# A change to a kernel

A Trainium2 kernel in raw Bass. Each change is traced through the code before it is run; then its result is given, and at the end why.

## The inputs

From the reference program:

~~~python
kernel_name = 'mk_decoder_preln_d1_seqx_r8_9339b6'
~~~

The reference program's inputs, by name, type and shape:

~~~text
x: float32 [16, 256, 128]
ctx_768: float32 [16, 1601, 96]
L0_attn_w_q: float32 [128, 128]
L0_attn_b_q: float32 [128]
L0_attn_w_k: float32 [128, 128]
L0_attn_b_k: float32 [128]
L0_attn_w_v: float32 [128, 128]
L0_attn_b_v: float32 [128]
L0_attn_w_out: float32 [128, 128]
L0_attn_b_out: float32 [128]
L0_xattn_Wq: float32 [128, 1024]
L0_xattn_Wk: float32 [96, 1024]
L0_xattn_Wv: float32 [96, 1024]
L0_xattn_Wo: float32 [1024, 128]
L0_xattn_bo: float32 [128]
L0_ffn_attention_mask: float32 [4, 1, 512, 512]
L0_ffn_position_ids: int32 [4, 512]
L0_ffn_router_w: float32 [128, 1]
L0_ffn_router_b: float32 [1]
L0_ffn_wq: float32 [128, 128]
L0_ffn_wk: float32 [128, 128]
L0_ffn_wv: float32 [128, 128]
L0_ffn_wo: float32 [128, 128]
L0_ffn_w1: float32 [128, 512]
L0_ffn_w2: float32 [512, 128]
L0_ffn_ln1: float32 [128]
L0_ffn_ln2: float32 [128]
~~~

## The kernel

This version passes the check below. Parts that the changes do not touch are left out, as marked.

~~~python
from collections import namedtuple
from contextlib import ExitStack
import numpy as np
import concourse.bass as bass
from concourse import mybir
F32 = mybir.dt.float32
BF16 = mybir.dt.bfloat16
F16 = mybir.dt.float16
I32 = mybir.dt.int32
ALU = mybir.AluOpType
ACT = mybir.ActivationFunctionType
AX_X = mybir.AxisListType.X
AX_XY = mybir.AxisListType.XY
P = 128
B, S, D = 16, 256, 128
T = S // P
NC, DC = 1601, 96
H, DH = 16, 64
KT = 13
KP = -(-NC // KT)
KFULL = NC - (KP - 1) * KT
EVEN_ROWS = KP // 16 * 16
HP = H // 2
QD = 4
MC = H * DC // P
QC = MC // QD
W2 = 2 * S
TILES = HP * KT
TOTAL = B * TILES
LAST_PAIRS = TOTAL // 2 - 4
F = 512
FH, FD = 16, 8
CAP = S // 8
NSEL = CAP - 1
MB, MS = 4, 512
NG = B // 4
LN_EPS, RMS_EPS = 1e-5, 1e-6
ROPE_BASE = 10000.0
PRING = 10
ERING = 12
AV_LAG = 8
ROUND_LAG = 2
LO_LAG = 4
NQ = 4
NKEY = KT * KP // NQ
EARLY = 4
SA_SCALE = float(D) ** -0.5
TURN = (6.28125, 0.00193500518798828125, 3.0199159819560e-07)
MAGIC = 1.5 * 2.0 ** 23
REST = 2.0 ** -6
KEEP = 1.0 - REST
SHIFT = 6
EXPONENT = 0x7F800000
SHIFT_ROW = 4096.0
LEAST = -3.0e38
PI = 3.1415925
Step = namedtuple("Step", "kind a i")
def self_attention(b):
    return [(k, b) for k in ("ln_stats0", "ln0", "sa_t", "sa_qk", "sa_v", "sa_s", "sa_turn", "sa_o",
                             "ln_stats1", "sa_n2", "sa_f")]
def chosen(gq):
    kinds = ((1, "c_gather"), (0, "c_rs1"), (0, "c_ra1"), (1, "c_turn"), (1, "c_qkm"), (0, "c_rope"), (1, "c_val"),
             (1, "c_tqk"), (0, "c_keys"), (1, "c_sc"), (1, "c_texp"), (0, "c_den"), (1, "c_att"), (1, "c_tatt"),
             (1, "c_po"), (0, "c_rs2"), (0, "c_ra2"), (1, "c_thid"), (1, "c_up"), (1, "c_down"))
    return [(u, (k, gq)) for u, k in kinds] + [(1, ("c_scat", gq, b4)) for b4 in range(4)]
SA_PLACES = (4, 6, 8, 10, 30, 32, 56)
SEL_PLACE = 34
TURN_PLACES = (58, 60, 62, 64)
SIGMA_PLACE = 71
CHOSEN_PLACES = (82, 84, 86, 88, 90, 97)
Q_LEAD, MAX_LEAD, ROW_LEAD = 38, 35, 9
FIRST_HEADS = ((2, 4, 0, 6, 8), (4, 8, 7, 19, 20), (8, 12, 20, 40, 43), (12, 16, 43, 66, 69))
def beside_plan():
    at = {}
    for gq in range(NG - 1):
        places = iter([TILES * b + k for b in range(4 * gq + 4, 4 * gq + 8) for k in CHOSEN_PLACES])
        n = 0
        for uses_bank, step in chosen(gq):
            n = next(p for p in places if p > n) if uses_bank else n + 1
            at.setdefault(n // TILES, []).append((n % TILES, step))
    return at
def transposes_of(b):
    return [("ctx_t", b, part, t0, min(t0 + 7, KT)) for part in range(2) for t0 in (0, 7)]
def context_of(b):
    return [(k, b, x) for k in ("ctx_hi", "ctx_lo") for x in range(2)]
def spread(steps, first, last):
    return [(first + k * (last - first + 1) // len(steps), step) for k, step in enumerate(steps)]
def maximum(n, ht):
    return [("diff", n, ht), ("base", n, ht), ("fold", n, ht)]
def ahead(n):
    if n == 0:
        todo = [(max(KT * hp - Q_LEAD, 5 * hp - 5), ("q", n, hp)) for hp in range(2, HP)]
        groups = FIRST_HEADS
    else:
        todo = [(KT * hp - Q_LEAD, ("q", n, hp)) for hp in range(HP)]
# ... lines 96 to 102 left out
def plan(b, beside):
    n = b + 1
    todo = [(k, step) for k, step in ahead(b) if k >= 0]
    if b >= 1:
        after = AV_LAG + KT + 5
# ... lines 108 to 110 left out
    if b == 0:
        todo += [(k, ("gm", q, part)) for k, (q, part) in enumerate(((0, 2), (0, 3), (1, 2), (1, 3)))]
# ... lines 113 to 131 left out
    turns = transposes_of(0)
# ... lines 133 to 139 left out
    groups, todo = beside_plan(), []
# ... lines 141 to 159 left out
        done = n - AV_LAG - (KT - 1)
        if done >= 2 and (done - 2) % KT == 0:
            out.append(("norm", (done - 2) // KT))
        for late, step in ((1, ("turn_u", 0)), (3, ("turn_u", 1)), (5, ("proj",))):
# ... lines 164 to 176 left out
SPARE = {
    "sa_t": "sa_xT", "sa_qk": "sa_k", "sa_v": "sa_vp", "sa_s": "sa_ex", "sa_turn": "sa_exT", "sa_o": "sa_x1",
    "sa_f": "x2_lo", "wvo": "crow", "ctx_t": "ct", "q": "q_lo", "placemax": "pm_hi", "turn_u": "ut", "proj": "pj_x",
# ... lines 180 to 185 left out
    def __init__(self, eng):
        self.eng, self.seen = eng, {}
    def wait_ge(self, sem, value):
        if self.seen.get(id(sem), 0) < value:
            self.eng.wait_ge(sem, value)
            self.seen[id(sem)] = value
def build(nc, a, out):
    with ExitStack() as ctx:
        def sb(name, shape, dt=F32, until=ctx):
            return until.enter_context(nc.sbuf_tensor(name, shape, dt))
        sems = {}
        def sg(name):
            if name not in sems:
                sems[name] = ctx.enter_context(nc.semaphore(name))
            return sems[name]
        pe, act, dve, pool, sp = nc.tensor, nc.scalar, nc.vector, nc.gpsimd, nc.sync
        PS = ctx.enter_context(nc.psum_tensor("PS", [P, 8, 512], F32))
        ident = sb("ident", [P, P])
# ... lines 204 to 213 left out
        wvo = sb("wvo", [P, P])
        cols = sb("cols", [P, 3])
        xbo = sb("xbo", [P, P])
        crow = sb("crow", [P, P])
# ... lines 218 to 226 left out
        posi = sb("posi", [P, MB, T], I32)
        msk = sb("msk", [P, MB, T, S])
        X = sb("X", [P, B * T, D])
        XW = D + 1 + FD
        X3 = sb("X3", [P, 4, T, XW])
        GT = sb("GT", [P, 4, T, CAP])
        stats = sb("stats", [P, 3, T, 6])
        mv = sb("mv", [P, 3, T, 2])
        rstd = sb("rstd", [P, 3, T])
        junk = sb("junk", [P, 8, S], BF16)
        cnt = sb("cnt", [P, 2, 3, T])
        wraw = sb("wraw", [P, 2, T])
        keep = sb("keep", [P, 2, T])
        rank = sb("rank", [P, 2, T])
        posf = sb("posf", [P, MB * T])
        ang = sb("ang", [P, MB * T, FD // 2])
        turns = sb("turns", [P, MB * T, FD // 2])
        trig = sb("trig", [P, MB, T, 2, FD // 2])
        XS = sb("XS", [P, XW])
# ... lines 246 to 248 left out
        ss = sb("ss", [P, 2])
# ... lines 250 to 252 left out
        QK = sb("QK", [P, 2, FH, 2, FD // 2])
        QR = sb("QR", [P, 2, FH, 2, FD // 2])
        rt = sb("rt", [P, 2, 2 * FH, FD // 2])
        fqkT = sb("fqkT", [P, 2, P])
        VX = sb("VX", [P, 4, FH // 4, 32])
        KX = sb("KX", [P, 4, FH, CAP])
        SC = sb("SC", [P, FH, CAP])
        fmx = sb("fmx", [P, FH])
        fden = sb("fden", [P, FH])
        ON = sb("ON", [P, FH, FD])
        oT = sb("oT", [P, P])
        XA = sb("XA", [P, D])
        hn2T = sb("hn2T", [P, P])
        GTt = sb("GTt", [P, T, 4 * CAP])
        spread_keys = KX[:, :, :, :].rearrange("p b h k -> p b (h k)")
        HT = spread_keys[:, 0, :].rearrange("p (f n) -> p f n", n=P)
        eT = spread_keys[:, 1, :].rearrange("p (h q) -> p h q", q=P)
        hn4 = spread_keys[:, 2, :].rearrange("p (b r k) -> p b r k", b=4, r=4)
        GS = spread_keys[:, 3, 0:T * P].rearrange("p (t q) -> p t q", q=P)
        X2T = sb("X2T", [P, 2, 2, S], BF16)
        G = sb("G", [P, 2, H, DC], BF16)
        M = sb("M", [P, MC, D])
        rden_u = sb("rden_u", [P, 2, 4])
# ... lines 276 to 280 left out
        AH = sb("AH", [DC + 1, H * S], F16)
        AL = sb("AL", [DC, H * S], F16)
        KD = [sb(f"KD{i}", [DC, 2 * NKEY], F16) for i in range(2)]
# ... lines 284 to 286 left out
        sigma = sb("sigma", [P, 4])
        u_scale = sb("u_scale", [P, 4])
        U = [sb(f"U{i}", [P, 4, DC + 1]) for i in range(2)]
        Un = [sb(f"Un{i}", [P, T, 4, DC]) for i in range(2)]
        UT = sb("UT", [P, T, QC, P])
# ... lines 292 to 299 left out
        den = sb("den", [P, T])
        rden = sb("rden", [P, T])
# ... lines 302 to 312 left out
        PF = sb("PF", [KP, PRING, W2])
        EH = sb("EH", [KP, ERING, W2], F16)
        EL = sb("EL", [KP, ERING, W2], F16)
# ... lines 316 to 320 left out
        GM_BANKS = ((2, 3, 6, 6), (4, 5, 6, 6))
        HEAD_BANKS = (7, 6, 0, 1)
        TAIL_BANKS = (0, 1, 2, 3, 4, 6, 7)
        LAST_TURN = ("turn_u", B - 1, QD - 1, 1)
        LAST_SUMS = B * HP - 1
        G2 = G[:, :, :, :].rearrange("p w (j e) c -> p w e j c", e=2)
        M_CHUNKS = [of for m in range(HP // 2)
                    for of in (((2 * m, 0),), ((2 * m, P), (2 * m + 1, -64)), ((2 * m + 1, 64),))]
        CONST_IDENT, CONST_TURNS, CONST_ALL = 5, 12, 28
        HALVES = (slice(0, 7), slice(7, KT))
        BUSY = {("sa_t", 0): 8, ("sa_qk", 0): 1, ("sa_turn", 0): 3, ("sa_o", 0): 2,
# ... lines 332 to 344 left out
        M_PLACED = {}
# ... lines 346 to 349 left out
        def rounded(p):
            if p >= LAST_PAIRS:
                return sg("eh_act"), p - LAST_PAIRS + LAST_PAIRS // 4 + 1
            return (sg("eh_act"), p // 4 + 1) if p % 4 == 0 else (sg("eh_dve"), p // 4 * 3 + p % 4)
        def lowered(p):
            return (sg("lo_dve"), p - LAST_PAIRS + 1) if p >= LAST_PAIRS else (sg("lo_pool"), p + 1)
        def bank_of(s):
            k = spare_place[(s.kind, *s.a)]
            if k < head_upto:
                return HEAD_BANKS[k % 4]
            if (s.kind, *s.a) == LAST_TURN:
                return 2
            return 7 if k < tail_from else TAIL_BANKS[(k - tail_from) % 7]
        def left(s):
            return sg(SPARE[s.kind]), s.i * (T if s.kind == "sel_row" else 1)
        def last_of_head(bank):
            return left([s for k, s in enumerate(spare[:head_upto]) if HEAD_BANKS[k % 4] == bank][-1])
        def freed(s):
            k = spare_place[(s.kind, *s.a)]
            if k == head_upto:
                return last_of_head(7)
            if (s.kind, *s.a) == LAST_TURN:
                return sg("relu"), len(fold_of)
            before = k - 4 if k < head_upto else k - 1 if k < tail_from else k - 7
            if before < 0 or tail_from <= k < tail_from + 6:
                return None
            if k == tail_from + 6:
                before = tail_from - 1
            return left(spare[before])
        def base_bank(b, ht):
            return 4 if b == 0 and ht < 2 * T and ht % 2 else 0
        fold_of = {s.a: s.i for s in order if s.kind == "fold"}
        def tensor_program():
            w = Waits(pe)
            def bank_free(s):
                k = spare_place[(s.kind, *s.a)]
                if tail_from <= k < tail_from + 6:
                    w.wait_ge(sg("un_last"), 1)
                    w.wait_ge(sg("relu"), len(fold_of))
                    w.wait_ge(sg("fold"), len(fold_of))
                    w.wait_ge(sg("ex"), TOTAL)
                elif freed(s):
                    w.wait_ge(*freed(s))
                return bank_of(s)
            w.wait_ge(sg("const"), CONST_IDENT)
            wide = identb[:, :].rearrange("p (o c) -> p o c", o=1).to_broadcast([P, 4, P])
            def keep_busy(*step):
                bank = 6 if step == ("placemax", 0, 0, 2) else 5
                for _ in range(BUSY.get(step, 0)):
                    pe.matmul(PS[:, bank, :], identb[:, :], wide, start=True, stop=True)
            for s in order:
# ... lines 401 to 473 left out
                elif k == "proj":
                    b, qd = s.a
                    last = (b, qd) == (B - 1, QD - 1)
                    w.wait_ge(sg("ut"), T * i - 1)
                    kb = bank_of(s) if last else bank_free(s)
                    w.wait_ge(sg("m_done"), 2 * (qd // 2 + 1))
                    for t in range(T):
                        if t == T - 1:
                            w.wait_ge(sg("ut_last" if last else "ut"), 1 if last else T * i)
                        for c in range(QC):
                            m = pe.matmul(PS[:, kb, t * D:(t + 1) * D], UT[:, t, c, :], M[:, qd * QC + c, :],
                                          start=(c == 0), stop=(c == QC - 1))
# ... lines 486 to 512 left out
                elif k == "sigma":
                    w.wait_ge(sg("cmx"), i)
                    kb = bank_free(s)
                    pe.transpose(PS[:, kb, 0:KP], cmx[:, :].to_broadcast([KP, P]),
                                 ident[0:KP, 0:KP]).then_inc(sg("sg_mm"), 1)
                elif k == "sa_t":
                    w.wait_ge(sg("xn"), i)
# ... lines 520 to 711 left out
        def scalar_program():
# ... lines 713 to 720 left out
            for s in order:
# ... lines 722 to 755 left out
                elif k == "turn_u" and (k, *s.a) != LAST_TURN:
                    b, qd, t = s.a
                    w.wait_ge(sg("ut_mm"), i)
                    w.wait_ge(sg("pj_mm"), b * QD + qd)
                    act.activation(UT[:, t, :, :], PS[:, bank_of(s), 0:QC * P].rearrange("p (c q) -> p c q", q=P),
                                   ACT.Copy, scale=u_scale[:, b % 4:b % 4 + 1]).then_inc(sg("ut"), 1)
# ... lines 762 to 829 left out
                elif k == "gm" and s.a[1] < 2:
# ... lines 831 to 833 left out
                    act.activation(G2[:, 0, even, 4 * q:4 * q + 4, :], g, ACT.Copy,
                                   scale=DH ** -0.5).then_inc(sg("g_hi"), 1)
                elif k == "trig":
                    w.wait_ge(sg("trig_step"), 12)
# ... lines 838 to 875 left out
        def vector_program():
            w = Waits(dve)
            dve.memset(wvd[:, :, :], 0.0).then_inc(sg("wvd_zero"), 1)
            def normalize(which, b, dst_of, done):
                w.wait_ge(sg(f"ln_rstd{which}"), b + 1)
                for t in range(T):
                    m = dve.tensor_scalar(dst_of(t), X[:, T * b + t, :], mv[:, which, t, 0:1],
                                          rstd[:, which, t:t + 1], ALU.subtract, ALU.mult)
                m.then_inc(sg(done), 1)
            for s in order:
                k, i = s.kind, s.i
# ... lines 887 to 925 left out
                elif k == "norm" and s.a[0] == LAST_SUMS:
# ... lines 927 to 930 left out
                    dve.reciprocal(rden_u[:, x % 2, :], sums[:, :, DC]).then_inc(sg("ur_last"), 1)
                    w.wait_ge(sg("ur_last"), 1)
                    w.wait_ge(sg("ut_mm"), T * (B * QD - 2))
                    dve.tensor_tensor(
                        Un[1][:, :, 2:4, :].rearrange("p t h c -> p h t c"),
# ... lines 936 to 938 left out
                elif k == "norm":
                    x, = s.a
                    w.wait_ge(sg("u"), x + 1)
                    if x >= 2:
                        w.wait_ge(sg("un"), x - 1)
                    dve.reciprocal(rden_u[:, x % 2, :], U[x % 2][:, :, DC]).then_inc(sg("u_r"), 1)
                elif (k, *s.a) == LAST_TURN:
                    b, qd, t = s.a
                    w.wait_ge(sg("ut_mm"), i)
                    w.wait_ge(sg("pj_mm"), b * QD + qd)
                    dve.tensor_scalar(UT[:, t, :, :], PS[:, bank_of(s), 0:QC * P].rearrange("p (c q) -> p c q", q=P),
                                      u_scale[:, b % 4:b % 4 + 1], None, ALU.mult).then_inc(sg("ut_last"), 1)
                elif k == "proj":
                    b, qd = s.a
                    w.wait_ge(sg("pj_mm"), i)
                    w.wait_ge(sg("bo_added"), b + 1)
                    w.wait_ge(sg("pj_x"), i - 1)
                    dve.tensor_tensor(X[:, T * b:T * b + T, :], PS[:, bank_of(s), 0:T * D].rearrange("p (t d) -> p t d", d=D),
                                      X[:, T * b:T * b + T, :], ALU.add).then_inc(sg("pj_x"), 1)
                elif k == "ctx_scale" and s.a[0] == 0:
                    w.wait_ge(sg("sigma"), 1)
                    dve.tensor_scalar(Cf[:, :, :], Cf[:, :, :], sigma[0:KP, 0:1], None,
                                      ALU.mult).then_inc(sg("c_scaled"), 1)
# ... lines 962 to 966 left out
                elif k == "sigma":
# ... lines 968 to 970 left out
                    w.wait_ge(sg("sg_mm"), i)
                    dve.tensor_reduce(e, PS[:, bank_of(s), 0:KP], AX_X, ALU.max).then_inc(sg("sg_max"), 1)
                    w.wait_ge(sg("sg_max"), i)
                    dve.tensor_scalar(e, e, 2.0 ** -60, None, ALU.max).then_inc(sg("sg_step"), 1)
                    w.wait_ge(sg("sg_step"), 3 * i - 2)
                    dve.tensor_scalar(e.bitcast(I32), e.bitcast(I32), EXPONENT, None, ALU.bitwise_and).then_inc(sg("sg_step"), 1)
                    w.wait_ge(sg("sg_step"), 3 * i - 1)
                    dve.tensor_scalar(inverse.bitcast(I32), e.bitcast(I32), -1.0, float((254 + SHIFT + 6) << 23), ALU.mult,
                                      ALU.add).then_inc(sg("sg_step"), 1)
                    w.wait_ge(sg("sg_step"), 3 * i)
                    dve.tensor_scalar(u_scale[:, j:j + 1], top[:, j:j + 1], 2.0 ** -SHIFT, None,
                                      ALU.mult).then_inc(sg("sigma"), 1)
                elif k == "ctx_lo":
                    b, x = s.a
# ... lines 985 to 991 left out
                elif k in ("ln_stats0", "ln_stats1", "ln_stats2"):
# ... lines 993 to 1004 left out
                    m.then_inc(sg(f"ln_stats{which}"), 1)
                    w.wait_ge(sg(f"ln_stats{which}"), i)
                    for t in range(T):
                        m = dve.bn_aggr(mv[:, which, t, :], stats[:, which, t, :])
                    m.then_inc(sg(f"ln_mv{which}"), 1)
                elif k == "ln0":
                    b, = s.a
# ... lines 1012 to 1023 left out
                elif k == "sa_o":
                    b, = s.a
                    w.wait_ge(sg("sa_ex"), i)
                    dve.reciprocal(rden[:, :], den[:, :]).then_inc(sg("sa_rden"), 1)
                    w.wait_ge(sg("sa_o_mm"), i)
                    w.wait_ge(sg("sa_xc"), i)
                    w.wait_ge(sg("sa_rden"), i)
# ... lines 1031 to 1050 left out
                    dve.tensor_tensor(crow[:, :], PS[:, bank_of(s), P:2 * P], brow[:, :], ALU.add).then_inc(sg("crow"), 1)
                elif k == "gm":
# ... lines 1053 to 1061 left out
                    else:
                        w.wait_ge(sg("m_mm"), 2 * q + even + 1)
                        c0 = (2 * q + even) * QC
                        dve.tensor_copy(M[:, c0:c0 + QC, :], PS[:, bank, 0:QC * P].rearrange(
                            "p (c d) -> p c d", d=P)).then_inc(sg("m_done"), 1)
                elif k == "trig":
                    n, f = MB * T, FD // 2
                    step = 0
                    w.wait_ge(sg("in_pos"), 16)
                    w.wait_ge(sg("const"), CONST_TURNS)
                    dve.tensor_copy(posf[:, :], posi[:, :, :].rearrange("p b t -> p (b t)")).then_inc(sg("trig_step"), 1)
                    w.wait_ge(sg("trig_step"), 1)
                    dve.tensor_tensor(ang[:, :, :], posf[:, :].rearrange("p (n o) -> p n o", o=1).to_broadcast([P, n, f]),
                                      inv_freq[:, :].rearrange("p (o f) -> p o f", o=1).to_broadcast([P, n, f]),
                                      ALU.mult).then_inc(sg("trig_step"), 1)
                    w.wait_ge(sg("trig_step"), 2)
                    dve.tensor_scalar(turns[:, :, :], ang[:, :, :], float(1 / (2 * np.pi)), MAGIC, ALU.mult,
                                      ALU.add).then_inc(sg("trig_step"), 1)
                    w.wait_ge(sg("trig_step"), 3)
                    dve.tensor_scalar(turns[:, :, :], turns[:, :, :], -MAGIC, None, ALU.add).then_inc(sg("trig_step"), 1)
                    for j, part in enumerate(TURN):
                        w.wait_ge(sg("trig_step"), 4 + j)
                        dve.scalar_tensor_tensor(out=ang[:, :, :], in0=turns[:, :, :], scalar=-part, in1=ang[:, :, :],
                                                 op0=ALU.mult, op1=ALU.add).then_inc(sg("trig_step"), 1)
                    tr = trig[:, :, :, :, :].rearrange("p b t w f -> p (b t) w f")
                    w.wait_ge(sg("trig_step"), 7)
                    dve.tensor_scalar(tr[:, :, 0, :], ang[:, :, :], float(np.pi / 2), None,
                                      ALU.add).then_inc(sg("trig_step"), 1)
                    w.wait_ge(sg("trig_step"), 8)
                    dve.tensor_scalar(turns[:, :, :], tr[:, :, 0, :], PI, -2 * np.pi, ALU.is_gt,
                                      ALU.mult).then_inc(sg("trig_step"), 1)
                    w.wait_ge(sg("trig_step"), 9)
                    dve.tensor_tensor(tr[:, :, 0, :], tr[:, :, 0, :], turns[:, :, :], ALU.add).then_inc(sg("trig_step"), 1)
                    w.wait_ge(sg("trig_step"), 10)
                    dve.tensor_scalar(tr[:, :, 0, :], tr[:, :, 0, :], -PI, PI, ALU.max, ALU.min).then_inc(sg("trig_step"), 1)
                    dve.tensor_scalar(tr[:, :, 1, :], ang[:, :, :], -PI, PI, ALU.max, ALU.min).then_inc(sg("trig_step"), 1)
                elif k == "sel_w":
# ... lines 1099 to 1110 left out
                    m.then_inc(sg("wraw"), 1)
                    w.wait_ge(sg("wraw"), i)
# ... lines 1113 to 1129 left out
                elif k == "sel_rank":
# ... lines 1131 to 1134 left out
                    dve.tensor_scalar(keep[:, j, :], cnt[:, j, 1, :], NSEL + 0.5, None,
                                      ALU.is_gt).then_inc(sg("sel_keep"), 1)
                    w.wait_ge(sg("sel_keep"), i)
# ... lines 1138 to 1172 left out
                elif k == "c_rope":
# ... lines 1174 to 1182 left out
                    dve.tensor_tensor(rt[:, 1, :, :], src[:, :, 0, :], si, ALU.mult).then_inc(sg("c_rt"), 1)
                    w.wait_ge(sg("c_rt"), i)
                    dve.tensor_tensor(dst[:, :, 0, :], dst[:, :, 0, :], rt[:, 0, :, :], ALU.subtract)
                    dve.tensor_tensor(dst[:, :, 1, :], dst[:, :, 1, :], rt[:, 1, :, :], ALU.add).then_inc(sg("c_rope"), 1)
                elif k == "c_val":
                    w.wait_ge(sg("cv_mm"), i)
# ... lines 1189 to 1200 left out
                elif k == "c_sc":
                    w.wait_ge(sg("csc_mm"), i)
                    w.wait_ge(sg("const"), CONST_ALL)
                    dve.scalar_tensor_tensor(
# ... lines 1205 to 1207 left out
                        in1=msel[:, 0:NSEL].rearrange("p (o k) -> p o k", o=1).to_broadcast([P, FH, NSEL]),
                        op0=ALU.mult, op1=ALU.add).then_inc(sg("c_sc0"), 1)
                    w.wait_ge(sg("c_sc0"), i)
                    dve.tensor_reduce(fmx[:, :], SC[:, :, 0:NSEL], AX_X, ALU.max).then_inc(sg("c_fmx"), 1)
                    w.wait_ge(sg("c_fmx"), i)
# ... lines 1213 to 1215 left out
                elif k == "c_den":
                    w.wait_ge(sg("c_exp"), i)
                    dve.tensor_reduce(fden[:, :], SC[:, :, 0:NSEL], AX_X, ALU.add).then_inc(sg("c_d0"), 1)
                    w.wait_ge(sg("c_d0"), i)
                    dve.reciprocal(fden[:, :], fden[:, :]).then_inc(sg("c_den"), 1)
                elif k == "c_att":
                    w.wait_ge(sg("cat_mm"), i)
# ... lines 1223 to 1245 left out
        def pool_program():
            w = Waits(pool)
            made = 0
            def const(*made_now):
                nonlocal made
                for ins in made_now:
                    made += 1
                    ins.then_inc(sg("const"), 1)
            def const_ready():
                w.wait_ge(sg("const"), made)
            def rsqrt(dst, var, n, scale, eps, eps_done, done, i):
                pool.tensor_scalar(dst, var, scale, eps, ALU.mult, ALU.add).then_inc(sg(eps_done), 1)
                w.wait_ge(sg(eps_done), i)
                pool.tensor_tensor(dst, dst, minus_half[:, 0:n], ALU.pow).then_inc(sg(done), 1)
            for t in (ident, identb):
                const(pool.memset(t[:, :], 0.0))
# ... lines 1262 to 1268 left out
            for s in order:
# ... lines 1270 to 1302 left out
                elif k in ("ln_stats0", "ln_stats1", "ln_stats2"):
                    which = int(k[-1])
                    w.wait_ge(sg(f"ln_mv{which}"), i)
                    rsqrt(rstd[:, which, :], mv[:, which, :, 1], T, 1.0, LN_EPS, f"ln_eps{which}", f"ln_rstd{which}", i)
                elif k == "lo" and s.a[0] < LAST_PAIRS:
# ... lines 1308 to 1347 left out
                elif k in ("c_rs1", "c_rs2"):
                    n = int(k[-1])
                    w.wait_ge(sg(f"c_ss{n}"), i)
                    rsqrt(ss[:, n - 1:n], ss[:, n - 1:n], 1, 1.0 / D, RMS_EPS, f"c_eps{n}", f"c_rms{n}", i)
# ... lines 1352 to 1357 left out
            def row(name):
                return a[name].rearrange("(o n) -> o n", o=1).to_broadcast([P, a[name].shape[0]])
            def load_x(b):
                sp.dma_start(X4[:, b, :, :], x_dram[:, b, :, :]).then_inc(sg(f"in_x{min(b, 2)}"), 16)
            def load_context(b):
                c, upto = a["ctx_768"], (KP - 1) * KT
                if b >= 1:
                    w.wait_ge(sg("c_split"), 2 * b)
                whole = c[b, 0:upto, :].rearrange("(p t) d -> p t d", t=KT)
                for ps in (slice(0, EVEN_ROWS), slice(EVEN_ROWS, KP - 1)):
                    sp.dma_start(Cf[ps, :, :], whole[ps, :, :]).then_inc(sg("in_ctx"), 16)
                sp.dma_start(Cf[KP - 1:KP, 0:KFULL, :],
                             c[b, upto:NC, :].rearrange("(o t) d -> o t d", o=1)).then_inc(sg("in_ctx"), 16)
                sp.dma_start(Cf[KP - 1:KP, KFULL:KT, :],
                             c[b, NC - (KT - KFULL):NC, :].rearrange("(o t) d -> o t d", o=1)).then_inc(sg("in_ctx"), 16)
# ... lines 1373 to 1429 left out
_NAMES = {
# ... lines 1431 to 1437 left out
_TRANSPOSED = {
# ... lines 1439 to 1441 left out
def kernel(**inputs):
# ... lines 1443 to 1446 left out
    for names, flip in ((_NAMES, False), (_TRANSPOSED, True)):
        for name, source in names.items():
# ... lines 1449 to 1451 left out
            aps[name] = nc.dram_tensor(f"in_{name}", v.shape, mybir.dt.from_np(v.dtype), kind="ExternalInput").ap()
    out = nc.dram_tensor("out_x", (B, S, D), F32, kind="ExternalOutput").ap()
# ... lines 1454 to 1457 left out
~~~

## The check

Each version is built for the chip and then run in the instruction-level simulator with its race detector on. The run must end, and the outputs must be finite and agree with the reference within bounds. A version can fail by a data race, a semaphore race, a deadlock, NaN or inf, wrong values, a read of memory that it has not written, or a refusal by the build. The simulator fills memory that was never written with NaN and refuses most reads of bytes that still belong to an earlier tile. The race detector takes semaphore waits and drains, with what follows from them, as order. Queue order serves between TensorE's matmuls and transposes, except in the row-tile case below; on another engine it does not order a compute instruction's write after an earlier compute instruction's read, whatever the distance. It also counts as data races, when nothing orders them, two engines on one PSUM bank and 32-partition quadrant, reads included; two matmuls from different row tiles of one tiling mode into one bank and quadrant; and two Pool instructions in which different Q7 cores both read or both write the same 16 partitions, the cores being counted from each operand's start partition. A wait on an engine's compute instruction covers its earlier compute instructions. Most reads of SBUF or PSUM bytes last written under another tensor's name are refused, padding included.

## Change 1, to the kernel above

~~~diff
--- before.py
+++ after.py
@@ -109,6 +109,7 @@
                  (SEL_PLACE + 1, ("sel_count", b - 1, 0)), (SEL_PLACE + 3, ("sel_count", b - 1, 1)),
                  (SEL_PLACE + 10, ("sel_rank", b - 1))]
     if b == 0:
+        todo += [(5, ("mtop",))] + [(10 + 4 * qd, ("msplit", qd)) for qd in range(QD)]
         todo += [(k, ("gm", q, part)) for k, (q, part) in enumerate(((0, 2), (0, 3), (1, 2), (1, 3)))]
         todo += [(9, ("ln_stats0", 1)), (12, ("ln0", 1))]
         todo += [(10 + 4 * x, ("load_x", x)) for x in range(2, B)] + [(72, ("load_rest",))]
@@ -176,7 +177,7 @@
     return steps
 SPARE = {
     "sa_t": "sa_xT", "sa_qk": "sa_k", "sa_v": "sa_vp", "sa_s": "sa_ex", "sa_turn": "sa_exT", "sa_o": "sa_x1",
-    "sa_f": "x2_lo", "wvo": "crow", "ctx_t": "ct", "q": "q_lo", "placemax": "pm_hi", "turn_u": "ut", "proj": "pj_x",
+    "sa_f": "x2_lo", "wvo": "crow", "ctx_t": "ct", "q": "q_lo", "placemax": "pm_hi", "turn_u": "ut_lo", "mtop": "mt_max", "proj": "pj_x",
     "sigma": "sg_max",
     "sel_row": "sel_cnt", "c_gather": "cg_mr", "c_turn": "c_mrT", "c_qkm": "c_qk", "c_val": "c_vx", "c_tqk": "c_fqk",
     "c_sc": "c_sc0", "c_texp": "c_eT", "c_att": "c_on", "c_tatt": "c_oT", "c_po": "c_xa", "c_thid": "c_gs",
@@ -266,12 +267,13 @@
         GTt = sb("GTt", [P, T, 4 * CAP])
         spread_keys = KX[:, :, :, :].rearrange("p b h k -> p b (h k)")
         HT = spread_keys[:, 0, :].rearrange("p (f n) -> p f n", n=P)
+        MF = spread_keys[:, 0:3, :].rearrange("p b n -> p (b n)").rearrange("p (c d) -> p c d", d=D)
         eT = spread_keys[:, 1, :].rearrange("p (h q) -> p h q", q=P)
         hn4 = spread_keys[:, 2, :].rearrange("p (b r k) -> p b r k", b=4, r=4)
         GS = spread_keys[:, 3, 0:T * P].rearrange("p (t q) -> p t q", q=P)
         X2T = sb("X2T", [P, 2, 2, S], BF16)
         G = sb("G", [P, 2, H, DC], BF16)
-        M = sb("M", [P, MC, D])
+        M = sb("M", [P, 2, MC, D], F16)
         rden_u = sb("rden_u", [P, 2, 4])
         Cf = sb("Cf", [KP, KT, DC])
         Ch = [sb(f"Ch{i}", [KP, KT, DC + 1], F16) for i in range(2)]
@@ -286,9 +288,15 @@
         top = sb("top", [P, 4])
         sigma = sb("sigma", [P, 4])
         u_scale = sb("u_scale", [P, 4])
+        mmx = sb("mmx", [P, 1])
+        mtop = sb("mtop", [P, 1])
+        mscale = sb("mscale", [P, 1])
+        mkeep = sb("mkeep", [P, 1])
+        mback = sb("mback", [P, 1])
+        pscale = sb("pscale", [P, 4])
         U = [sb(f"U{i}", [P, 4, DC + 1]) for i in range(2)]
         Un = [sb(f"Un{i}", [P, T, 4, DC]) for i in range(2)]
-        UT = sb("UT", [P, T, QC, P])
+        UT = sb("UT", [P, 2, T, QC, P], F16)
         pmax = sb("pmax", [P, 2, H * T])
         mh = sb("mh", [H * T, P], F16)
         xn = sb("xn", [P, T, D])
@@ -473,16 +481,16 @@
                     m.then_inc(sg("q_mm"), 1)
                 elif k == "proj":
                     b, qd = s.a
-                    last = (b, qd) == (B - 1, QD - 1)
-                    w.wait_ge(sg("ut"), T * i - 1)
-                    kb = bank_of(s) if last else bank_free(s)
-                    w.wait_ge(sg("m_done"), 2 * (qd // 2 + 1))
-                    for t in range(T):
-                        if t == T - 1:
-                            w.wait_ge(sg("ut_last" if last else "ut"), 1 if last else T * i)
+                    w.wait_ge(sg("ut_lo"), T * i - 1)
+                    kb = bank_of(s) if (b, qd) == (B - 1, QD - 1) else bank_free(s)
+                    w.wait_ge(sg("m_split"), qd + 1)
+                    for t in range(T):
+                        w.wait_ge(sg("ut_lo"), T * i - 1 + t)
                         for c in range(QC):
-                            m = pe.matmul(PS[:, kb, t * D:(t + 1) * D], UT[:, t, c, :], M[:, qd * QC + c, :],
-                                          start=(c == 0), stop=(c == QC - 1))
+                            for part in range(2):
+                                m = pe.matmul(PS[:, kb, t * D:(t + 1) * D], UT[:, part, t, c, :],
+                                              M[:, part, qd * QC + c, :], start=(c + part == 0),
+                                              stop=(c + part == QC))
                     m.then_inc(sg("pj_mm"), 1)
                 elif k == "turn_u":
                     b, qd, t = s.a
@@ -515,6 +523,10 @@
                     kb = bank_free(s)
                     pe.transpose(PS[:, kb, 0:KP], cmx[:, :].to_broadcast([KP, P]),
                                  ident[0:KP, 0:KP]).then_inc(sg("sg_mm"), 1)
+                elif k == "mtop":
+                    w.wait_ge(sg("mmx"), 1)
+                    kb = bank_free(s)
+                    pe.transpose(PS[:, kb, 0:P], mmx[:, :].to_broadcast([P, P]), ident[:, :]).then_inc(sg("mt_mm"), 1)
                 elif k == "sa_t":
                     w.wait_ge(sg("xn"), i)
                     w.wait_ge(sg("const"), CONST_IDENT)
@@ -753,12 +765,12 @@
                     if i > 2:
                         w.wait_ge(sg("fold"), i - 2)
                     act.activation(over[:, i % 2, :, :], PS[:, 2:4, 0:NKEY], ACT.Relu).then_inc(sg("relu"), 1)
-                elif k == "turn_u" and (k, *s.a) != LAST_TURN:
+                elif k == "turn_u":
                     b, qd, t = s.a
                     w.wait_ge(sg("ut_mm"), i)
                     w.wait_ge(sg("pj_mm"), b * QD + qd)
-                    act.activation(UT[:, t, :, :], PS[:, bank_of(s), 0:QC * P].rearrange("p (c q) -> p c q", q=P),
-                                   ACT.Copy, scale=u_scale[:, b % 4:b % 4 + 1]).then_inc(sg("ut"), 1)
+                    act.activation(UT[:, 0, t, :, :], PS[:, bank_of(s), 0:QC * P].rearrange("p (c q) -> p c q", q=P),
+                                   ACT.Copy, scale=REST).then_inc(sg("ut"), 1)
                 elif k == "q":
                     b, hp = s.a
                     w.wait_ge(sg("q_mm"), i)
@@ -833,8 +845,13 @@
                     g = PS[:, GM_BANKS[q][even], :].rearrange("p (h c) -> p h c", c=P)[:, :, 0:DC]
                     act.activation(G2[:, 0, even, 4 * q:4 * q + 4, :], g, ACT.Copy,
                                    scale=DH ** -0.5).then_inc(sg("g_hi"), 1)
+                elif k == "msplit":
+                    qd, = s.a
+                    cs = slice(qd * QC, qd * QC + QC)
+                    w.wait_ge(sg("m_scale"), 1)
+                    act.activation(M[:, 0, cs, :], MF[:, cs, :], ACT.Copy, scale=mkeep[:, :]).then_inc(sg("m_hi"), 1)
                 elif k == "trig":
-                    w.wait_ge(sg("trig_step"), 12)
+                    w.wait_ge(sg("trig_in"), 1)
                     act.activation(trig[:, :, :, :, :], trig[:, :, :, :, :], ACT.Sin).then_inc(sg("trig"), 1)
                 elif k == "c_gather":
                     w.wait_ge(sg("cg_mm"), i)
@@ -876,12 +893,24 @@
         def vector_program():
             w = Waits(dve)
             dve.memset(wvd[:, :, :], 0.0).then_inc(sg("wvd_zero"), 1)
+            own = 0
+            def own_step():
+                nonlocal own
+                own += 1
+                return sg("dve_step"), 1
+            def own_steps():
+                return sg("dve_step"), own
             def normalize(which, b, dst_of, done):
                 w.wait_ge(sg(f"ln_rstd{which}"), b + 1)
                 for t in range(T):
                     m = dve.tensor_scalar(dst_of(t), X[:, T * b + t, :], mv[:, which, t, 0:1],
                                           rstd[:, which, t:t + 1], ALU.subtract, ALU.mult)
                 m.then_inc(sg(done), 1)
+            def scale_sums(b):
+                w.wait_ge(sg("sigma"), b + 1)
+                w.wait_ge(*own_steps())
+                dve.tensor_scalar(pscale[:, b % 4:b % 4 + 1], mback[:, :], u_scale[:, b % 4:b % 4 + 1], None,
+                                  ALU.mult).then_inc(sg("p_scale"), 1)
             for s in order:
                 k, i = s.kind, s.i
                 if k == "round" and s.a[0] % 4 and s.a[0] < LAST_PAIRS:
@@ -928,8 +957,8 @@
                     sums = PS[:, 6, 0:4 * (DC + 1)].rearrange("p (q c) -> p q c", c=DC + 1)
                     w.wait_ge(sg("av"), TOTAL)
                     w.wait_ge(sg("un"), x - 1)
-                    dve.reciprocal(rden_u[:, x % 2, :], sums[:, :, DC]).then_inc(sg("ur_last"), 1)
-                    w.wait_ge(sg("ur_last"), 1)
+                    dve.reciprocal(rden_u[:, x % 2, :], sums[:, :, DC]).then_inc(*own_step())
+                    w.wait_ge(*own_steps())
                     w.wait_ge(sg("ut_mm"), T * (B * QD - 2))
                     dve.tensor_tensor(
                         Un[1][:, :, 2:4, :].rearrange("p t h c -> p h t c"),
@@ -942,19 +971,48 @@
                     if x >= 2:
                         w.wait_ge(sg("un"), x - 1)
                     dve.reciprocal(rden_u[:, x % 2, :], U[x % 2][:, :, DC]).then_inc(sg("u_r"), 1)
-                elif (k, *s.a) == LAST_TURN:
+                elif k == "turn_u":
                     b, qd, t = s.a
-                    w.wait_ge(sg("ut_mm"), i)
+                    w.wait_ge(sg("ut"), i)
                     w.wait_ge(sg("pj_mm"), b * QD + qd)
-                    dve.tensor_scalar(UT[:, t, :, :], PS[:, bank_of(s), 0:QC * P].rearrange("p (c q) -> p c q", q=P),
-                                      u_scale[:, b % 4:b % 4 + 1], None, ALU.mult).then_inc(sg("ut_last"), 1)
+                    dve.scalar_tensor_tensor(out=UT[:, 1, t, :, :], in0=UT[:, 0, t, :, :], scalar=-KEEP / REST,
+                                             in1=PS[:, bank_of(s), 0:QC * P].rearrange("p (c q) -> p c q", q=P),
+                                             op0=ALU.mult, op1=ALU.add).then_inc(sg("ut_lo"), 1)
+                elif k == "mtop":
+                    w.wait_ge(sg("m_done"), 4)
+                    dve.tensor_reduce(mmx[:, :], MF[:, :, :], AX_XY, ALU.max,
+                                      apply_absolute_value=True).then_inc(sg("mmx"), 1)
+                    w.wait_ge(sg("mt_mm"), 1)
+                    dve.tensor_reduce(mtop[:, :], PS[:, bank_of(s), 0:P], AX_X, ALU.max).then_inc(sg("mt_max"), 1)
+                    w.wait_ge(sg("mt_max"), 1)
+                    dve.tensor_scalar(mtop[:, :], mtop[:, :], 2.0 ** -60, None, ALU.max).then_inc(*own_step())
+                    w.wait_ge(*own_steps())
+                    dve.tensor_scalar(mtop[:, :].bitcast(I32), mtop[:, :].bitcast(I32), EXPONENT, None,
+                                      ALU.bitwise_and).then_inc(*own_step())
+                    w.wait_ge(*own_steps())
+                    dve.tensor_scalar(mscale[:, :].bitcast(I32), mtop[:, :].bitcast(I32), -1.0,
+                                      float((254 + SHIFT + 6) << 23), ALU.mult, ALU.add).then_inc(*own_step())
+                    dve.tensor_scalar(mback[:, :], mtop[:, :], 2.0 ** -SHIFT, None, ALU.mult).then_inc(*own_step())
+                    w.wait_ge(*own_steps())
+                    dve.tensor_scalar(mkeep[:, :], mscale[:, :], KEEP, None, ALU.mult).then_inc(sg("m_scale"), 1)
+                elif k == "msplit":
+                    qd, = s.a
+                    cs = slice(qd * QC, qd * QC + QC)
+                    w.wait_ge(sg("m_hi"), qd + 1)
+                    dve.scalar_tensor_tensor(out=M[:, 1, cs, :], in0=MF[:, cs, :], scalar=mscale[:, :], in1=M[:, 0, cs, :],
+                                             op0=ALU.mult, op1=ALU.subtract).then_inc(sg("m_split"), 1)
+                    if qd == 0:
+                        scale_sums(0)
                 elif k == "proj":
                     b, qd = s.a
                     w.wait_ge(sg("pj_mm"), i)
                     w.wait_ge(sg("bo_added"), b + 1)
                     w.wait_ge(sg("pj_x"), i - 1)
-                    dve.tensor_tensor(X[:, T * b:T * b + T, :], PS[:, bank_of(s), 0:T * D].rearrange("p (t d) -> p t d", d=D),
-                                      X[:, T * b:T * b + T, :], ALU.add).then_inc(sg("pj_x"), 1)
+                    w.wait_ge(sg("p_scale"), b + 1)
+                    dve.scalar_tensor_tensor(out=X[:, T * b:T * b + T, :],
+                                             in0=PS[:, bank_of(s), 0:T * D].rearrange("p (t d) -> p t d", d=D),
+                                             scalar=pscale[:, b % 4:b % 4 + 1], in1=X[:, T * b:T * b + T, :],
+                                             op0=ALU.mult, op1=ALU.add).then_inc(sg("pj_x"), 1)
                 elif k == "ctx_scale" and s.a[0] == 0:
                     w.wait_ge(sg("sigma"), 1)
                     dve.tensor_scalar(Cf[:, :, :], Cf[:, :, :], sigma[0:KP, 0:1], None,
@@ -971,15 +1029,17 @@
                     w.wait_ge(sg("sg_mm"), i)
                     dve.tensor_reduce(e, PS[:, bank_of(s), 0:KP], AX_X, ALU.max).then_inc(sg("sg_max"), 1)
                     w.wait_ge(sg("sg_max"), i)
-                    dve.tensor_scalar(e, e, 2.0 ** -60, None, ALU.max).then_inc(sg("sg_step"), 1)
-                    w.wait_ge(sg("sg_step"), 3 * i - 2)
-                    dve.tensor_scalar(e.bitcast(I32), e.bitcast(I32), EXPONENT, None, ALU.bitwise_and).then_inc(sg("sg_step"), 1)
-                    w.wait_ge(sg("sg_step"), 3 * i - 1)
+                    dve.tensor_scalar(e, e, 2.0 ** -60, None, ALU.max).then_inc(*own_step())
+                    w.wait_ge(*own_steps())
+                    dve.tensor_scalar(e.bitcast(I32), e.bitcast(I32), EXPONENT, None, ALU.bitwise_and).then_inc(*own_step())
+                    w.wait_ge(*own_steps())
                     dve.tensor_scalar(inverse.bitcast(I32), e.bitcast(I32), -1.0, float((254 + SHIFT + 6) << 23), ALU.mult,
-                                      ALU.add).then_inc(sg("sg_step"), 1)
-                    w.wait_ge(sg("sg_step"), 3 * i)
+                                      ALU.add).then_inc(*own_step())
+                    w.wait_ge(*own_steps())
                     dve.tensor_scalar(u_scale[:, j:j + 1], top[:, j:j + 1], 2.0 ** -SHIFT, None,
                                       ALU.mult).then_inc(sg("sigma"), 1)
+                    if b >= 1:
+                        scale_sums(b)
                 elif k == "ctx_lo":
                     b, x = s.a
                     w.wait_ge(sg("c_hi"), 2 * b + x + 1)
@@ -1002,8 +1062,8 @@
                         w.wait_ge(sg("x3"), i - 1)
                     for t in range(T):
                         m = dve.bn_stats(stats[:, which, t, :], X[:, T * b + t, :])
-                    m.then_inc(sg(f"ln_stats{which}"), 1)
-                    w.wait_ge(sg(f"ln_stats{which}"), i)
+                    m.then_inc(*own_step())
+                    w.wait_ge(*own_steps())
                     for t in range(T):
                         m = dve.bn_aggr(mv[:, which, t, :], stats[:, which, t, :])
                     m.then_inc(sg(f"ln_mv{which}"), 1)
@@ -1024,10 +1084,10 @@
                 elif k == "sa_o":
                     b, = s.a
                     w.wait_ge(sg("sa_ex"), i)
-                    dve.reciprocal(rden[:, :], den[:, :]).then_inc(sg("sa_rden"), 1)
+                    dve.reciprocal(rden[:, :], den[:, :]).then_inc(*own_step())
                     w.wait_ge(sg("sa_o_mm"), i)
                     w.wait_ge(sg("sa_xc"), i)
-                    w.wait_ge(sg("sa_rden"), i)
+                    w.wait_ge(*own_steps())
                     for t in range(T):
                         m = dve.scalar_tensor_tensor(out=X[:, T * b + t, :], in0=PS[:, bank_of(s), t * P:(t + 1) * P],
                                                      scalar=rden[:, t:t + 1], in1=X[:, T * b + t, :],
@@ -1062,39 +1122,38 @@
                     else:
                         w.wait_ge(sg("m_mm"), 2 * q + even + 1)
                         c0 = (2 * q + even) * QC
-                        dve.tensor_copy(M[:, c0:c0 + QC, :], PS[:, bank, 0:QC * P].rearrange(
+                        dve.tensor_copy(MF[:, c0:c0 + QC, :], PS[:, bank, 0:QC * P].rearrange(
                             "p (c d) -> p c d", d=P)).then_inc(sg("m_done"), 1)
                 elif k == "trig":
                     n, f = MB * T, FD // 2
-                    step = 0
                     w.wait_ge(sg("in_pos"), 16)
                     w.wait_ge(sg("const"), CONST_TURNS)
-                    dve.tensor_copy(posf[:, :], posi[:, :, :].rearrange("p b t -> p (b t)")).then_inc(sg("trig_step"), 1)
-                    w.wait_ge(sg("trig_step"), 1)
+                    dve.tensor_copy(posf[:, :], posi[:, :, :].rearrange("p b t -> p (b t)")).then_inc(*own_step())
+                    w.wait_ge(*own_steps())
                     dve.tensor_tensor(ang[:, :, :], posf[:, :].rearrange("p (n o) -> p n o", o=1).to_broadcast([P, n, f]),
                                       inv_freq[:, :].rearrange("p (o f) -> p o f", o=1).to_broadcast([P, n, f]),
-                                      ALU.mult).then_inc(sg("trig_step"), 1)
-                    w.wait_ge(sg("trig_step"), 2)
+                                      ALU.mult).then_inc(*own_step())
+                    w.wait_ge(*own_steps())
                     dve.tensor_scalar(turns[:, :, :], ang[:, :, :], float(1 / (2 * np.pi)), MAGIC, ALU.mult,
-                                      ALU.add).then_inc(sg("trig_step"), 1)
-                    w.wait_ge(sg("trig_step"), 3)
-                    dve.tensor_scalar(turns[:, :, :], turns[:, :, :], -MAGIC, None, ALU.add).then_inc(sg("trig_step"), 1)
+                                      ALU.add).then_inc(*own_step())
+                    w.wait_ge(*own_steps())
+                    dve.tensor_scalar(turns[:, :, :], turns[:, :, :], -MAGIC, None, ALU.add).then_inc(*own_step())
                     for j, part in enumerate(TURN):
-                        w.wait_ge(sg("trig_step"), 4 + j)
+                        w.wait_ge(*own_steps())
                         dve.scalar_tensor_tensor(out=ang[:, :, :], in0=turns[:, :, :], scalar=-part, in1=ang[:, :, :],
-                                                 op0=ALU.mult, op1=ALU.add).then_inc(sg("trig_step"), 1)
+                                                 op0=ALU.mult, op1=ALU.add).then_inc(*own_step())
                     tr = trig[:, :, :, :, :].rearrange("p b t w f -> p (b t) w f")
-                    w.wait_ge(sg("trig_step"), 7)
+                    w.wait_ge(*own_steps())
                     dve.tensor_scalar(tr[:, :, 0, :], ang[:, :, :], float(np.pi / 2), None,
-                                      ALU.add).then_inc(sg("trig_step"), 1)
-                    w.wait_ge(sg("trig_step"), 8)
+                                      ALU.add).then_inc(*own_step())
+                    w.wait_ge(*own_steps())
                     dve.tensor_scalar(turns[:, :, :], tr[:, :, 0, :], PI, -2 * np.pi, ALU.is_gt,
-                                      ALU.mult).then_inc(sg("trig_step"), 1)
-                    w.wait_ge(sg("trig_step"), 9)
-                    dve.tensor_tensor(tr[:, :, 0, :], tr[:, :, 0, :], turns[:, :, :], ALU.add).then_inc(sg("trig_step"), 1)
-                    w.wait_ge(sg("trig_step"), 10)
-                    dve.tensor_scalar(tr[:, :, 0, :], tr[:, :, 0, :], -PI, PI, ALU.max, ALU.min).then_inc(sg("trig_step"), 1)
-                    dve.tensor_scalar(tr[:, :, 1, :], ang[:, :, :], -PI, PI, ALU.max, ALU.min).then_inc(sg("trig_step"), 1)
+                                      ALU.mult).then_inc(*own_step())
+                    w.wait_ge(*own_steps())
+                    dve.tensor_tensor(tr[:, :, 0, :], tr[:, :, 0, :], turns[:, :, :], ALU.add).then_inc(*own_step())
+                    w.wait_ge(*own_steps())
+                    dve.tensor_scalar(tr[:, :, 0, :], tr[:, :, 0, :], -PI, PI, ALU.max, ALU.min).then_inc(*own_step())
+                    dve.tensor_scalar(tr[:, :, 1, :], ang[:, :, :], -PI, PI, ALU.max, ALU.min).then_inc(sg("trig_in"), 1)
                 elif k == "sel_w":
                     b, = s.a
                     j = b % 4
@@ -1108,8 +1167,8 @@
                         m = dve.tensor_tensor_reduce(out=junk[:, 6 + t, 0:D], in0=X3[:, j, t, 0:D], in1=rwr[:, :],
                                                      scale=1.0, scalar=0.0, op0=ALU.mult, op1=ALU.add,
                                                      accum_out=wraw[:, b % 2, t:t + 1])
-                    m.then_inc(sg("wraw"), 1)
-                    w.wait_ge(sg("wraw"), i)
+                    m.then_inc(*own_step())
+                    w.wait_ge(*own_steps())
                     dve.tensor_copy(X3[:, j, :, D + 1:XW], trig[:, min(b, MB - 1), :, :, :].rearrange(
                         "p t w f -> p t (w f)"))
                     dve.tensor_scalar(X3[:, j, :, D], wraw[:, b % 2, :], rbc[:, 0:1], None,
@@ -1133,8 +1192,8 @@
                     w.wait_ge(sg("sel_cnt"), T * i)
                     dve.tensor_tensor(rank[:, j, :], cnt[:, j, 0, :], cnt[:, j, 2, :], ALU.add)
                     dve.tensor_scalar(keep[:, j, :], cnt[:, j, 1, :], NSEL + 0.5, None,
-                                      ALU.is_gt).then_inc(sg("sel_keep"), 1)
-                    w.wait_ge(sg("sel_keep"), i)
+                                      ALU.is_gt).then_inc(*own_step())
+                    w.wait_ge(*own_steps())
                     if b >= 4:
                         w.wait_ge(sg("cq_mm"), b // 4)
                         w.wait_ge(sg("cg_gtt"), b // 4)
@@ -1180,8 +1239,8 @@
                     dve.tensor_tensor(dst[:, :, 0, :], src[:, :, 0, :], co, ALU.mult)
                     dve.tensor_tensor(dst[:, :, 1, :], src[:, :, 1, :], co, ALU.mult)
                     dve.tensor_tensor(rt[:, 0, :, :], src[:, :, 1, :], si, ALU.mult)
-                    dve.tensor_tensor(rt[:, 1, :, :], src[:, :, 0, :], si, ALU.mult).then_inc(sg("c_rt"), 1)
-                    w.wait_ge(sg("c_rt"), i)
+                    dve.tensor_tensor(rt[:, 1, :, :], src[:, :, 0, :], si, ALU.mult).then_inc(*own_step())
+                    w.wait_ge(*own_steps())
                     dve.tensor_tensor(dst[:, :, 0, :], dst[:, :, 0, :], rt[:, 0, :, :], ALU.subtract)
                     dve.tensor_tensor(dst[:, :, 1, :], dst[:, :, 1, :], rt[:, 1, :, :], ALU.add).then_inc(sg("c_rope"), 1)
                 elif k == "c_val":
@@ -1208,15 +1267,15 @@
                         in1=msel[:, 0:NSEL].rearrange("p (o k) -> p o k", o=1).to_broadcast([P, FH, NSEL]),
                         op0=ALU.mult, op1=ALU.add).then_inc(sg("c_sc0"), 1)
                     w.wait_ge(sg("c_sc0"), i)
-                    dve.tensor_reduce(fmx[:, :], SC[:, :, 0:NSEL], AX_X, ALU.max).then_inc(sg("c_fmx"), 1)
-                    w.wait_ge(sg("c_fmx"), i)
+                    dve.tensor_reduce(fmx[:, :], SC[:, :, 0:NSEL], AX_X, ALU.max).then_inc(*own_step())
+                    w.wait_ge(*own_steps())
                     dve.tensor_tensor(SC[:, :, 0:NSEL], SC[:, :, 0:NSEL],
                                       fmx[:, :].rearrange("p (h o) -> p h o", o=1).to_broadcast([P, FH, NSEL]),
                                       ALU.subtract).then_inc(sg("c_scs"), 1)
                 elif k == "c_den":
                     w.wait_ge(sg("c_exp"), i)
-                    dve.tensor_reduce(fden[:, :], SC[:, :, 0:NSEL], AX_X, ALU.add).then_inc(sg("c_d0"), 1)
-                    w.wait_ge(sg("c_d0"), i)
+                    dve.tensor_reduce(fden[:, :], SC[:, :, 0:NSEL], AX_X, ALU.add).then_inc(*own_step())
+                    w.wait_ge(*own_steps())
                     dve.reciprocal(fden[:, :], fden[:, :]).then_inc(sg("c_den"), 1)
                 elif k == "c_att":
                     w.wait_ge(sg("cat_mm"), i)
@@ -1253,9 +1312,12 @@
                     ins.then_inc(sg("const"), 1)
             def const_ready():
                 w.wait_ge(sg("const"), made)
-            def rsqrt(dst, var, n, scale, eps, eps_done, done, i):
-                pool.tensor_scalar(dst, var, scale, eps, ALU.mult, ALU.add).then_inc(sg(eps_done), 1)
-                w.wait_ge(sg(eps_done), i)
+            roots = 0
+            def rsqrt(dst, var, n, scale, eps, done):
+                nonlocal roots
+                roots += 1
+                pool.tensor_scalar(dst, var, scale, eps, ALU.mult, ALU.add).then_inc(sg("pool_eps"), 1)
+                w.wait_ge(sg("pool_eps"), roots)
                 pool.tensor_tensor(dst, dst, minus_half[:, 0:n], ALU.pow).then_inc(sg(done), 1)
             for t in (ident, identb):
                 const(pool.memset(t[:, :], 0.0))
@@ -1303,7 +1365,7 @@
                 elif k in ("ln_stats0", "ln_stats1", "ln_stats2"):
                     which = int(k[-1])
                     w.wait_ge(sg(f"ln_mv{which}"), i)
-                    rsqrt(rstd[:, which, :], mv[:, which, :, 1], T, 1.0, LN_EPS, f"ln_eps{which}", f"ln_rstd{which}", i)
+                    rsqrt(rstd[:, which, :], mv[:, which, :, 1], T, 1.0, LN_EPS, f"ln_rstd{which}")
                 elif k == "lo" and s.a[0] < LAST_PAIRS:
                     n = 2 * s.a[0] + 1
                     f, r = n % PRING, n % ERING
@@ -1348,7 +1410,7 @@
                 elif k in ("c_rs1", "c_rs2"):
                     n = int(k[-1])
                     w.wait_ge(sg(f"c_ss{n}"), i)
-                    rsqrt(ss[:, n - 1:n], ss[:, n - 1:n], 1, 1.0 / D, RMS_EPS, f"c_eps{n}", f"c_rms{n}", i)
+                    rsqrt(ss[:, n - 1:n], ss[:, n - 1:n], 1, 1.0 / D, RMS_EPS, f"c_rms{n}")
                 elif k == "c_turn":
                     w.wait_ge(sg("c_hnT"), i)
                     pool.tensor_copy(hn4[:, :, :, :], hnT[:, :].rearrange("p (b o k) -> p b o k", o=1, k=32)
~~~

### Trace

1. The hunks, in order.
- `plan` gains `mtop` at place 5 and `msplit` at 10, 14, 18, 22 of batch 0.
- `SPARE` frees `turn_u` banks by `ut_lo` and adds `mtop` by `mt_max`.
- `MF` is a view of KX. `M` becomes [P,2,12,128] F16 and `UT` [P,2,2,3,128] F16. Six small tensors appear.
- PE: `proj` takes two parts and waits `ut_lo` and `m_split`; there is a new `mtop` transpose.
- ACT: every `turn_u` writes part 0; `msplit` writes `M[:,0]`; `trig` waits `trig_in`.
- DVE: `own_step`/`own_steps` on `dve_step` replace many semaphores. `scale_sums`, `turn_u`, `mtop`, `msplit` and a scaled `proj` are new. `gm` copies into `MF`.
- Pool: `rsqrt` counts on `pool_eps`.

2. Shapes and space. MC = 16*96/128 = 12, QC = 3. KX per partition holds 4*16*32 words, 512 for each b. `MF` takes 3*512 = 1536 = 12*128 words, so the rearrange closes exactly. Old `M` took 12*128*4 = 6144 bytes; the new one takes 2*12*128*2 = 6144. `UT` took 2*3*128*4 = 3072 and still does. Growth is 36 bytes of data before padding; the total cannot be formed from the printed lines.

3. Does another user of KX meet `MF`? `HT`, `eT` and `hn4` lie on the same blocks, and all belong to the chosen steps, starting at batch 4 by `beside_plan`. `GS` is block 3, outside `MF`. The reads of `MF` end with msplit 3, and `proj` waits `m_split`, so the later DVE work that feeds the chosen steps follows them. The name is KX throughout, so the foreign-name rule is not touched. The left-out Pool constants could in principle set KX, but its blocks are overwritten by HT and eT in every group, so a preset could not survive in the passing code either. No printed line writes it early.

4. Is `MF` complete before the reduce? Four `gm` steps with parts 2 and 3 sit at places 0 to 3; c0 = (2q+even)*3 gives 0, 3, 6, 9, covering twelve chunks. Each increments `m_done`; `mtop` waits 4. The reduce yields `mmx`, and PE waits `mmx` 1 before transposing the [P,P] broadcast with the full identity. DVE waits `mt_mm` 1 and reduces 128 columns. The bank is released by `mt_max`, index 1. The DVE step stays between its two halves while PE reaches `mtop`; PE's bank wait names an earlier spare step. Nothing printed makes PE need a later DVE step, so no cycle is seen.

5. The scalar chain. `mtop` is clamped, own_step, waited; masked, own_step, waited; `mscale` and `mback` both increment, and `own_steps` asks for the whole count, so both are complete before `mkeep`. ACT waits `m_scale` 1 for `mkeep`. DVE later reads `mscale`, already covered. The integer constant is 266<<23; operands are multiples of 2^23, exact in the fp32 ALU, which the Trainium skill's VectorE page gives as the compute type. With the 2^-60 clamp, the exponent field stays below 254.

6. `msplit`. For qd = 0, ACT writes chunks 0:3 of part 0 as KEEP*mscale*m, DVE waits `m_hi` 1 and writes part 1 as mscale*m minus part 0. For qd = 3, chunks 9:12 and `m_hi` 4. PE `proj` waits `m_split` qd+1. Both SBUF inputs start at partition 0. Largest magnitude is under 2^13, inside fp16.

7. Does the two-part product give the right number? Let x be the transposed sum and m the scaled weight. Part 0 of UT is u0 = x/64 + e; part 1 is x - 63*u0 = x/64 - 63e, as KEEP/REST = 63. Weights are 63m/64 + d and m/64 - d. The sum of products: x*m/64, the first-order terms in d cancel, e terms 63em/64 - 63em/64 cancel, and 64*e*d is left, second order. Rounding of the small parts enters at about 2^-17 relative. The scale: x carries 64/top (old code multiplied it by top/64), m carries 2^12/mtop, and REST divides by 64; the product carries 2^12/(top*mtop). `pscale` = mtop/64 * top/64 undoes exactly that. Cross products are absent by design, so using only equal parts is not a loss.

8. PSUM accumulation in `proj`. start is true only for c = 0, part 0; stop only for c = 2, part 1, since 2+1 = QC and no other pair sums to 3. Column half t = 1 starts after t = 0 is complete; clearing bits of the bank then leaves the data of half 0, as the Trainium skill's PSUM page states. Both operands are F16.

9. `turn_u` hazards. ACT waits `ut_mm` i, reads the bank, writes part 0 and increments `ut`. DVE waits `ut` i, then reads part 0 and the same bank, so ACT and DVE are never on the bank together. The next PE writer waits `ut_lo`. Overwriting UT for the next qd: both engines wait `pj_mm` b*QD+qd, and that `proj` waited `ut_lo`, so the earlier DVE read of part 0 is also behind. PE waits: T*i-1 first, then T*i-1 for t = 0 and T*i for t = 1. First: 1, 2; a middle i = 32: 63, 64; last i = 64: 127, 128. Total increments are 16*4*2 = 128, including the last turn, so the removal of `ut_last` is matched. The last `proj` still takes its bank without `bank_free`; `ut_lo` 127 is at least as strong as the old `ut` wait, for DVE has waited `ut` 127. Only one input of the DVE instruction is PSUM.

10. `pscale`. `scale_sums(0)` is in msplit 0: it waits `sigma` 1 and all own steps, hence `mback`. Sigma 0 precedes `ctx_scale` of batch 0 and so the main part, by its use. For b >= 1 it follows sigma(b), after mtop. It increments `p_scale` in order of b; `proj` waits b+1. Overwriting slot b%4 comes after the `sigma` wait, a DVE increment later than the reads of batch b-4. The name `b` in that branch is set in lines left out.

11. Shared counters. `dve_step` is raised only by DVE, and each wait asks for every increment issued so far; no partial sum can meet it. In `trig`, the clamp of half 0 raises it and half 1 raises `trig_in`; a wait on the latter covers the earlier instruction, so ACT sees both halves. `ln_stats`, `sel_w`, `sel_rank`, `c_rope`, `c_sc`, `c_den` and `sa_o` pair one increment with one full wait before the dependent read. The last norm likewise. `pool_eps` reaches `roots` each time and is waited before the pow. The semaphore names fall: eighteen removed, eleven added. Left-out waits on removed names cannot be checked.

12. Other `proj` operands: PSUM in0, SBUF in1, pointer scalar from SBUF; legal. X is waited by `pj_x` i-1 as before. The `mtop` entry shifts spare indices by one; `freed` and `bank_of` both work from the same list, so their parity agrees.

13. Weighing. No printed place fails. The riskiest new access is the DVE read of UT part 0 and of the bank after ACT, closed by `w.wait_ge(sg("ut"), i)` with the bank released by `ut_lo`. What remains is the left-out scheduling and any unseen wait on a removed name. The forecast is a pass.

Verdict before the run: it passes the check (chance of passing: 82 in 100).

### Result

The version passed the check.

## Why change 1 passed

A near version deadlocked:

~~~text
DeadlockException: Deadlock detected!
simulate(): machine quiescent with 18 timeline(s) still parked — deadlock:
  Core 0: DVE waits for an instruction of its own.
  Core 0: DVE is stuck at I-35690 (TensorScalarPtr, kernel.py:912): sigma (Sem213) is 1 and must be >= 2. DVE I-35718 (TensorScalarPtr, kernel.py:1039) would add 1, but comes 18 instructions after this wait, on the same engine; 14 more instructions would add to it.
[cut]
~~~

From that version to this one:

~~~diff
--- before.py
+++ after.py
@@ -1002,6 +1002,6 @@
                     dve.scalar_tensor_tensor(out=M[:, 1, cs, :], in0=MF[:, cs, :], scalar=mscale[:, :], in1=M[:, 0, cs, :],
                                              op0=ALU.mult, op1=ALU.subtract).then_inc(sg("m_split"), 1)
-                    if qd < 2:
-                        scale_sums(qd)
+                    if qd == 0:
+                        scale_sums(0)
                 elif k == "proj":
                     b, qd = s.a
@@ -1039,5 +1039,5 @@
                     dve.tensor_scalar(u_scale[:, j:j + 1], top[:, j:j + 1], 2.0 ** -SHIFT, None,
                                       ALU.mult).then_inc(sg("sigma"), 1)
-                    if b >= 2:
+                    if b >= 1:
                         scale_sums(b)
                 elif k == "ctx_lo":
~~~

The place most easily broken is `scale_sums`, which makes the Vector queue wait for a value that only this queue produces. Its first line is `w.wait_ge(sg("sigma"), b + 1)`, and `sigma` is raised by the Vector instruction of the `sigma` step that writes `u_scale`. The call must therefore stand after that instruction in the same stream.

The near version called `scale_sums(qd)` for `qd < 2`. At `msplit` 1 this asks for `sigma` 2, while the increment for batch 1 comes later. The message shows it: I-35690 is stuck with `sigma` at 1, and I-35718 "would add 1, but comes 18 instructions after this wait, on the same engine". The 14 more are batches 2 to 15.

Here `if qd == 0:` leaves only batch 0 in `msplit`, and its `sigma` 1 already stands at that point in the near run. `if b >= 1:` puts batch 1 directly behind its own `.then_inc(sg("sigma"), 1)`. The rule comes from the message and the code: an in-order queue cannot pass a wait that its own later instruction must meet.

`w.wait_ge(*own_steps())` in `scale_sums` covers `mback`; `w.wait_ge(sg("p_scale"), b + 1)` orders the read of `pscale`. In `turn_u`, `w.wait_ge(sg("ut"), i)` keeps Vector off the bank until Scalar has left it.

On a chip. No chip run of this version is shown, and a pass in the simulator leaves that open.

The trace in hindsight. The forecast was right. Step 10 decided it, placing each `scale_sums` call after the `sigma` increment that it waits for; steps 7 and 9 closed the arithmetic and the `turn_u` hand-over. Recounted: 36 added bytes, 128 increments of `ut_lo`, 18 semaphore names removed and 11 added, `pscale` = top*mtop/4096.

Steps that leaned on left-out lines: 3 (no early preset of KX), 4 (no cycle around `mtop`), 10 (`b` in the `sigma` branch, and that `sigma` 1 and `mtop` come first), 11 (no wait on a removed name) and 12 (bank indices). The pass settles these for the simulator; the near message also shows `sigma` at 1 when the second call waits.

To carry over. When a helper that waits on a semaphore is called from several steps of one engine's stream, and the same engine raises that semaphore, check for each call and each batch number that the increment is issued before the wait.
